# A change to a kernel

A Trainium2 kernel in Tile for eight cores. Each change is traced through the code before it is run; then its result is given, and at the end why.

## The inputs

From the reference program:

~~~python
kernel_name = 'mk_macaron_d1_jaxref_r8_93d57e'
_drawn_inputs = setup_float32
def setup_float32(seed: int=0):
    np.random.seed(seed)
    _w = jnp.asarray
    def _L0_attn_setup():
        import jax, jax.numpy as jnp
        import numpy as np
        B, L, IN_DIM = (4, 256, 128)
        H, D = (16, 64)
        OUT_DIM = 128
        key = jax.random.key(0)
        k1, k2, k3 = jax.random.split(key, 3)
        inputs = jax.random.normal(k1, (B, L, IN_DIM), dtype=jnp.float32)
        W_qkv = jax.random.normal(k2, (IN_DIM, 3 * H * D), dtype=jnp.float32) * IN_DIM ** (-0.5)
        W_out = jax.random.normal(k3, (H * D, OUT_DIM), dtype=jnp.float32) * (H * D) ** (-0.5)
        return {'inputs': inputs, 'W_qkv': W_qkv, 'W_out': W_out}
    _L0_attn_in = _L0_attn_setup()
    def _L0_ffn_setup():
        import jax, jax.numpy as jnp
        import numpy as np
        E, K = (8, 4)
        B, S, D = (4, 128, 128)
        H = D * 2 * 4 // 3
        def _swiglu(u, w1, w2, w3):
            h = jnp.einsum('...d,hd->...h', u, w1)
            v = jnp.einsum('...d,hd->...h', u, w2)
            return jnp.einsum('...h,dh->...d', jax.nn.sigmoid(h) * h * v, w3)
        key = jax.random.key(0)
        ks = jax.random.split(key, 9)
        std = 0.02
        return {'x': jax.random.normal(ks[0], (B, S, D), jnp.float32), 'Wg': jax.random.normal(ks[1], (E, D), jnp.float32) * std, 'routing_bias': jnp.zeros((E,), jnp.float32), 'W1': jax.random.normal(ks[2], (E, H, D), jnp.float32) * std, 'W2': jax.random.normal(ks[3], (E, H, D), jnp.float32) * std, 'W3': jax.random.normal(ks[4], (E, D, H), jnp.float32) * std, 'Ws1': jax.random.normal(ks[5], (H, D), jnp.float32) * std, 'Ws2': jax.random.normal(ks[6], (H, D), jnp.float32) * std, 'Ws3': jax.random.normal(ks[7], (D, H), jnp.float32) * std}
    _L0_ffn_in = _L0_ffn_setup()
    _d = {'L0_attn_inputs': _L0_attn_in['inputs'], 'L0_attn_W_qkv': _L0_attn_in['W_qkv'], 'L0_attn_W_out': _L0_attn_in['W_out'], 'L0_ffn_Wg': _L0_ffn_in['Wg'], 'L0_ffn_routing_bias': _L0_ffn_in['routing_bias'], 'L0_ffn_W1': _L0_ffn_in['W1'], 'L0_ffn_W2': _L0_ffn_in['W2'], 'L0_ffn_W3': _L0_ffn_in['W3'], 'L0_ffn_Ws1': _L0_ffn_in['Ws1'], 'L0_ffn_Ws2': _L0_ffn_in['Ws2'], 'L0_ffn_Ws3': _L0_ffn_in['Ws3']}
    _x0 = _d['L0_attn_inputs']
    _d['L0_attn_inputs'] = jax.random.normal(jax.random.fold_in(jax.random.key(0), 1), (4, 512, 128), dtype=_x0.dtype)
    del _x0
    return _d
def setup_float32(seed=0):
    import zlib
    import numpy as np
    out = dict(_drawn_inputs(seed))
    spreads = {'L0_ffn_routing_bias': (0.0, 0.8)}
    factors = {'L0_ffn_Wg': 8.0,
     'L0_ffn_W1': 8.0,
     'L0_ffn_W2': 8.0,
     'L0_ffn_W3': 8.0,
     'L0_ffn_Ws1': 6.105,
     'L0_ffn_Ws2': 6.013,
     'L0_ffn_Ws3': 6.045}
    for name, (base, spread) in spreads.items():
        noise = np.random.default_rng([zlib.crc32(name.encode()), seed]).standard_normal(out[name].shape)
        drawn = base * np.exp(spread * noise) if base else spread * noise
        out[name] = jnp.asarray(drawn.astype(out[name].dtype))
    for name, factor in factors.items():
        out[name] = (out[name] * factor).astype(out[name].dtype)
    return out
def setup_inputs():
    return {k: jnp.asarray(v).astype(jnp.bfloat16) for k, v in setup_float32(0).items()}
~~~

## The kernel

This version passes the check below. Lines that stand in the diff are not repeated here, as marked.

~~~python
import numpy as np
import concourse.bass as bass
import concourse.tile as tile
from concourse import mybir
from concourse.masks import make_identity
from concourse.libnrt import PhysicalAddress, get_dma_mask_from_physical
F32, BF16 = mybir.dt.float32, mybir.dt.bfloat16
# ... lines 8 to 327 stand in the diff
~~~

## The check

Each version is built for the chip and then run in the instruction-level simulator with its race detector on. The run must end, and the outputs must be finite and agree with the reference within bounds. A version can fail by a data race, a semaphore race, a deadlock, NaN or inf, wrong values, a read of memory that it has not written, or a refusal by the build. The simulator fills memory that was never written with NaN and refuses most reads of bytes that still belong to an earlier tile. Tile gives a tile its slot at its first write; tiles of one tag take their slots in the order in which the code first writes them, while other ready work may be reordered; a deadlock over slots is found when the kernel is built.

## Change 1, to the kernel above

~~~diff
--- before.py
+++ after.py
@@ -8,320 +8,468 @@
 ACT = mybir.ActivationFunctionType
 ALU = mybir.AluOpType
 AX = mybir.AxisListType
+ENG = mybir.EngineType
 GROUP = [list(range(8))]
 H = 341
 C = 114
-W1O, W2O, W3O, WTOT = 0, 342, 684, 684 + 384
+W3O, WP = 2 * C, 2 * C + 128
 def input_shard_spec():
     every = ("core_a", "core_b", "hbm")
     return {
-        "L0_attn_inputs": (("core_a", "core_b"), None, None),
+        "L0_attn_inputs": (("core_a", "core_b"), "hbm", None),
         "L0_attn_W_out": ("hbm", None),
         "L0_ffn_W1": (every, None, None),
         "L0_ffn_W2": (every, None, None),
         "L0_ffn_W3": (every, None, None),
     }
 def mask_table():
-    out = np.zeros((2, 128, 128), np.float32)
-    i = np.arange(64)
-    for h in range(2):
-        tok = np.concatenate([64 * h + i, 64 * (1 - h) + i])
-        out[h] = (tok[:, None] <= tok[None, :]).astype(np.float32)
-    return out
+    tok = np.concatenate([np.arange(0, 128, 2), np.arange(1, 128, 2)])
+    return (tok[:, None] <= tok[None, :]).astype(np.float32)
 def kernel(tc, ins, outs):
     nc = tc.nc
     ins = {k: v[tuple(slice(None) for _ in v.shape)] for k, v in ins.items()}
     out = outs[0][:, :, :]
     with (
         tc.sbuf_pool(name="const", bufs=1) as const,
-        tc.sbuf_pool(name="work", bufs=1) as work,
         tc.sbuf_pool(name="roll", bufs=2) as roll,
+        tc.psum_pool(name="ps", bufs=1) as ps,
     ):
-        every = const.tile([128, 8, WTOT], BF16, name="every")
-        xrecv = const.tile([128, 256], BF16, name="xrecv")
-        yrecv = const.tile([128, 256], BF16, name="yrecv")
-        orecv = const.tile([128, 8, 256], BF16, name="orecv")
+        k = Kernel()
+        k.tc, k.nc, k.ins, k.out, k.const, k.roll, k.ps = tc, nc, ins, out, const, roll, ps
+        k.every = [const.tile([128, 8, WP], BF16, name=f"every{c}") for c in range(3)]
+        k.xrecv = const.tile([128, 256], BF16, name="xrecv")
+        k.yrecv = const.tile([128, 256], BF16, name="yrecv")
+        k.orecv = const.tile([128, 8, 256], BF16, name="orecv")
         with tc.collective(
             replica_groups=GROUP,
-            shared_outs=[every[:], xrecv[:], yrecv[:], orecv[:]],
-            sems=4,
+            shared_outs=[e[:] for e in k.every] + [k.xrecv[:], k.yrecv[:], k.orecv[:]],
+            sems=6,
         ) as cc:
-            s_w, s_x, s_y, s_o = cc.sems
-            body(tc, nc, ins, out, const, work, roll, cc, every, xrecv, yrecv, orecv, s_w, s_x, s_y, s_o)
-def pair_send(tc, cc, dst, src, sem):
-    for arm in tc.SwitchCoreId([mybir.EngineType.Pool], n=128):
-        me = arm.pa.phys
-        to = PhysicalAddress.from_phys(me ^ 1)
-        mask = get_dma_mask_from_physical(me, me ^ 1)
-        cc.remote_dma(dst, src, remote_sem=sem, pid=to.pnc, routing_id=to.rid, dma_engine_mask=mask)
-    cc.wait_inc(sem, 16, acquire=[dst])
-def body(tc, nc, ins, out, const, work, roll, cc, every, xrecv, yrecv, orecv, s_w, s_x, s_y, s_o):
-    ident = const.tile([128, 128], BF16, name="ident")
-    make_identity(nc, ident[:])
-    eps = const.tile([128, 1], F32, name="eps")
-    nc.vector.memset(eps[:], 1e-5)
-    pid = nc.gpsimd.partition_id()
-    half = nc.gpsimd.snap(pid % 2)
-    x0 = const.tile([128, 2, 128], BF16, name="x0")
-    xv = ins["L0_attn_inputs"][0].rearrange("(t pb two p) d -> two pb p t d", t=2, pb=2, two=2, p=64)
-    for pb in range(2):
-        nc.gpsimd.dma_start(
-            out=x0[pb * 64:(pb + 1) * 64, :, :],
-            in_=xv[bass.ds(half, 1), pb].rearrange("o p t d -> (o p) t d"),
-        )
-    def load_ffn(w1, w2, w3, tag):
-        raw = []
-        for nm, w, eng in (("a", w1, nc.sync), ("b", w2, nc.scalar)):
-            r = const.tile([128, 3, 128], BF16, name=f"raw{nm}{tag}")
-            nc.vector.memset(r[64:96, 2, :], 0.0)
-            eng.dma_start(out=r[:, 0:2, :], in_=w[0:256, :].rearrange("(c p) d -> p c d", p=128))
-            eng.dma_start(out=r[0:85, 2, :], in_=w[256:341, :])
-            raw.append(r)
-        r = const.tile([128, 342], BF16, name=f"rawc{tag}")
-        nc.vector.memset(r[:, 340:342], 0.0)
-        nc.sync.dma_start(out=r[:, 0:341], in_=w3)
-        raw.append(r)
-        return raw
-    raw_e = load_ffn(ins["L0_ffn_W1"][0], ins["L0_ffn_W2"][0], ins["L0_ffn_W3"][0], "e")
-    raw_s = load_ffn(ins["L0_ffn_Ws1"], ins["L0_ffn_Ws2"], ins["L0_ffn_Ws3"], "s")
-    wg = const.tile([8, 128], BF16, name="wg")
-    nc.scalar.dma_start(out=wg[:], in_=ins["L0_ffn_Wg"])
-    biasb = const.tile([128, 8], BF16, name="biasb")
-    nc.scalar.dma_start(out=biasb[:], in_=ins["L0_ffn_routing_bias"].unsqueeze(0).to_broadcast([128, 8]))
-    wqkv = const.tile([128, 3, 512], BF16, name="wqkv")
-    wv = ins["L0_attn_W_qkv"].rearrange("d (t two c) -> two d t c", t=3, two=2)
-    nc.gpsimd.dma_start(out=wqkv[:], in_=wv[bass.ds(half, 1)].rearrange("o d t c -> (o d) t c"))
-    mask = const.tile([128, 128], BF16, name="mask")
-    table = nc.inline_tensor(mask_table().astype(mybir.dt.np(BF16)), name="causal_table")
-    nc.gpsimd.dma_start(out=mask[:], in_=table[:, :, :][bass.ds(half, 1)].rearrange("o k q -> (o k) q"))
-    wo = const.tile([128, 4, 128], BF16, name="wo")
-    nc.sync.dma_start(out=wo[:], in_=ins["L0_attn_W_out"].rearrange("(c p) d -> p c d", p=128))
-    vaug = const.tile([128, 4, 8, 65], BF16, name="vaug")
-    nc.gpsimd.memset(vaug[:, :, :, 64:65], 1.0)
-    mine = const.tile([128, WTOT], BF16, name="mine")
-    shared = const.tile([128, WTOT], BF16, name="shared")
-    wgT = const.tile([128, 8], BF16, name="wgT")
-    nc.gpsimd.memset(mine[:, W3O:], 0.0)
-    def prep(raw, dst, psum):
-        pa = psum.tile([128, 2, 342], BF16, name="pa")
-        for i in range(2):
-            for c, n in enumerate((128, 128, 86)):
-                nc.tensor.transpose(pa[:, i, c * 128:c * 128 + n], raw[i][0:n, c, :], ident[0:n, 0:n])
-        pb = psum.tile([128, 3, 128], BF16, name="pb")
-        for c in range(3):
-            nc.tensor.transpose(pb[0:C, c, :], raw[2][:, c * C:(c + 1) * C], ident[:])
-        nc.vector.tensor_copy(dst[:, 0:684], pa[:].rearrange("p i n -> p (i n)"))
-        nc.scalar.copy(dst[0:C, W3O:], pb[0:C].rearrange("p c n -> p (c n)"))
-    with tc.psum_pool(name="ps0", bufs=1) as ps0:
-        prep(raw_e, mine, ps0)
-        inc_w = cc.remote_dma_broadcast_einops(
-            every[:], mine[:], remote_sem=s_w, repeat="R p f -> S p R f")
-        cc.wait_inc(s_w, inc_w, acquire=[every[:]])
-        prep(raw_s, shared, ps0)
-        pg = ps0.tile([128, 8], BF16, name="pg")
-        nc.tensor.transpose(pg[:], wg[:], ident[0:8, 0:8])
-        nc.vector.tensor_copy(wgT[:], pg[:])
-    def layernorm(x, tag):
-        st = work.tile([128, 2, 6], F32, name=f"st{tag}")
-        mv = work.tile([128, 2, 2], F32, name=f"mv{tag}")
-        rs = work.tile([128, 2], F32, name=f"rs{tag}")
-        xn = work.tile([128, 2, 128], BF16, name=f"xn{tag}")
+            k.cc = cc
+            k.s_w, (k.s_x, k.s_y, k.s_o) = cc.sems[0:3], cc.sems[3:6]
+            with tc.manual_schedule(engines={ENG.PE, ENG.Activation, ENG.DVE, ENG.Pool, ENG.SP}):
+                k.run()
+class Kernel:
+    def bank(self, name, dt=F32):
+        return self.ps.tile([128, 512], dt, name=name, bufs={"A": 4, "B": 2, "C": 2}[name])
+    def pair_send(self, dst, src, sem):
+        for arm in self.tc.SwitchCoreId([ENG.Pool], n=128):
+            me = arm.pa.phys
+            to = PhysicalAddress.from_phys(me ^ 1)
+            mask = get_dma_mask_from_physical(me, me ^ 1)
+            self.cc.remote_dma(dst, src, remote_sem=sem, pid=to.pnc, routing_id=to.rid, dma_engine_mask=mask)
+        self.cc.wait_inc(sem, 16, acquire=[dst])
+    def ln_stats(self, x, tag):
+        nc, const = self.nc, self.const
+        st = const.tile([128, 2, 6], F32, name=f"st{tag}")
+        mv = const.tile([128, 2, 2], F32, name=f"mv{tag}")
+        rs = const.tile([128, 2], F32, name=f"rs{tag}")
         for t in range(2):
             nc.vector.bn_stats(out=st[:, t, :], in_=x[:, t, :])
+        for t in range(2):
             nc.vector.bn_aggr(out=mv[:, t, :], in_=st[:, t, :])
-        nc.scalar.activation(out=rs[:], in_=mv[:, :, 1], func=ACT.Sqrt, bias=eps[:])
-        nc.vector.reciprocal(out=rs[:], in_=rs[:])
+        nc.scalar.activation(out=rs[:], in_=mv[:, :, 1], func=ACT.Ln, bias=self.eps[:])
+        nc.scalar.activation(out=rs[:], in_=rs[:], func=ACT.Exp, scale=-0.5)
+        return mv, rs
+    def ln_apply(self, x, mv, rs, tag):
+        nc = self.nc
+        xn = self.const.tile([128, 2, 128], BF16, name=f"xn{tag}")
+        pt = self.bank("B", BF16)
         for t in range(2):
             nc.vector.tensor_scalar(
                 out=xn[:, t, :], in0=x[:, t, :], scalar1=mv[:, t, 0:1], scalar2=rs[:, t:t + 1],
                 op0=ALU.subtract, op1=ALU.mult)
-        return xn
-    def ffn(x, xout, tag):
-        xn = layernorm(x, tag)
-        with (
-            tc.psum_pool(name=f"pm{tag}", bufs=1) as pm,
-            tc.psum_pool(name=f"p1{tag}", bufs=2) as p1,
-            tc.psum_pool(name=f"p2{tag}", bufs=2) as p2,
-        ):
-            xT = work.tile([128, 256], BF16, name=f"xT{tag}")
-            pt = pm.tile([128, 256], BF16, name="misc")
-            for t in range(2):
-                nc.tensor.transpose(pt[:, t * 128:(t + 1) * 128], xn[:, t, :], ident[:])
-            nc.vector.tensor_copy(xT[:], pt[:])
-            gp = pm.tile([128, 2, 8], F32, name="misc")
-            for t in range(2):
-                nc.tensor.matmul(gp[:, t, :], lhsT=xT[:, t * 128:(t + 1) * 128], rhs=wgT[:], start=True, stop=True)
-            gate = work.tile([128, 2, 8], F32, name=f"gate{tag}")
+            nc.tensor.transpose(pt[:, t * 128:(t + 1) * 128], xn[:, t, :], self.ident[:])
+        return pt
+    def gate(self, xT, tag):
+        nc, const = self.nc, self.const
+        gp = self.bank("B")
+        for t in range(2):
+            nc.tensor.matmul(gp[:, t * 8:t * 8 + 8], lhsT=xT[:, t * 128:(t + 1) * 128], rhs=self.wgT[:],
+                             start=True, stop=True)
+        gate = const.tile([128, 2, 8], F32, name=f"gate{tag}")
+        nc.vector.tensor_tensor(
+            out=gate[:], in0=gp[:, 0:16].rearrange("p (t e) -> p t e", t=2),
+            in1=self.biasb[:].unsqueeze(1).to_broadcast([128, 2, 8]), op=ALU.add)
+        top = const.tile([128, 2, 8], F32, name=f"top{tag}")
+        ex = const.tile([128, 2, 8], F32, name=f"ex{tag}")
+        sel = const.tile([128, 2, 8], F32, name=f"sel{tag}")
+        for t in range(2):
+            nc.vector.max(out=top[:, t, :], in_=gate[:, t, :])
+        nc.vector.tensor_tensor(
+            out=ex[:], in0=gate[:], in1=top[:, :, 0:1].to_broadcast([128, 2, 8]), op=ALU.subtract)
+        th = const.tile([128, 2, 8], F32, name=f"th{tag}")
+        den = const.tile([128, 2, 8], F32, name=f"den{tag}")
+        nc.scalar.activation(out=th[:], in_=ex[:], func=ACT.Tanh, scale=0.5)
+        nc.vector.tensor_tensor(
+            out=sel[:], in0=gate[:], in1=top[:, :, 3:4].to_broadcast([128, 2, 8]), op=ALU.is_ge)
+        nc.vector.tensor_scalar(out=den[:], in0=th[:], scalar1=-1.0, scalar2=1.0, op0=ALU.mult, op1=ALU.add)
+        nc.vector.reciprocal(out=den[:], in_=den[:])
+        nc.vector.scalar_tensor_tensor(
+            out=ex[:], in0=th[:], scalar=1.0, in1=den[:], op0=ALU.add, op1=ALU.mult)
+        nc.vector.tensor_tensor(out=sel[:], in0=sel[:], in1=ex[:], op=ALU.mult)
+        tot = const.tile([128, 2], F32, name=f"tot{tag}")
+        nc.vector.tensor_reduce(out=tot[:], in_=sel[:], axis=AX.X, op=ALU.add)
+        nc.vector.reciprocal(out=tot[:], in_=tot[:])
+        return sel, tot
+    def wsl(self, e, c, lo, n, rows=128):
+        return self.shared[0:rows, c, lo:lo + n] if e < 0 else self.every[c][0:rows, e, lo:lo + n]
+    def h1(self, unit, xT):
+        h = self.bank("A")
+        for i, (e, c) in enumerate(unit):
+            self.nc.tensor.matmul(h[0:C, i * 256:(i + 1) * 256], lhsT=self.wsl(e, c, 0, C), rhs=xT[:],
+                                  start=True, stop=True)
+        n = len(unit) * 256
+        s = self.roll.tile([128, 512], BF16, name="s", bufs=4)
+        self.nc.scalar.activation(out=s[0:C, 0:n], in_=h[0:C, 0:n], func=ACT.Silu)
+        return s
+    def h2(self, unit, s, rhs):
+        h = self.bank("B")
+        for i, (e, c) in enumerate(unit):
+            self.nc.tensor.matmul(h[0:C, i * 256:(i + 1) * 256], lhsT=self.wsl(e, c, C, C), rhs=rhs(e),
+                                  start=True, stop=True)
+        n = len(unit) * 256
+        g = self.roll.tile([128, 512], BF16, name="g", bufs=4)
+        self.nc.vector.tensor_tensor(out=g[0:C, 0:n], in0=s[0:C, 0:n], in1=h[0:C, 0:n], op=ALU.mult)
+        return g
+    def w3(self, acc, g, i, e, c, first, last):
+        for t in range(2):
+            self.nc.tensor.matmul(
+                acc[:, t * 128:(t + 1) * 128], lhsT=g[0:C, i * 256 + t * 128:i * 256 + (t + 1) * 128],
+                rhs=self.wsl(e, c, W3O, 128, C), start=(first and t == 0), stop=last, skip_group_check=True)
+    def run(self):
+        nc, tc, cc, ins, const, roll = self.nc, self.tc, self.cc, self.ins, self.const, self.roll
+        nc.scalar.preload_act_table_set("natural_log_exp_and_others")
+        raw1 = {}
+        raw3 = {}
+        for s in "es":
+            for m in "12":
+                raw1[s + m] = const.tile([128, 3, 128], BF16, name=f"raw{s}{m}")
+                nc.vector.memset(raw1[s + m][96:128, 2, :], 0.0)
+            raw3[s] = const.tile([128, 3 * C], BF16, name=f"raw{s}3")
+            nc.vector.memset(raw3[s][:, 340:342], 0.0)
+        mine = [const.tile([128, WP], BF16, name=f"mine{c}") for c in range(3)]
+        for c in range(3):
+            nc.vector.memset(mine[c][96:128, W3O:], 0.0)
+        self.eps = const.tile([128, 1], F32, name="eps")
+        nc.vector.memset(self.eps[:], 1e-5)
+        def load_a(eng, key, w):
+            eng.dma_start(out=raw1[key][0:C, 0:2, :], in_=w[0:2 * C, :].rearrange("(c p) d -> p c d", p=C))
+        def load_b(eng, key, w):
+            eng.dma_start(out=raw1[key][0:C - 1, 2, :], in_=w[2 * C:H, :])
+        x0 = const.tile([128, 2, 128], BF16, name="x0")
+        load_a(nc.sync, "e1", ins["L0_ffn_W1"][0])
+        load_a(nc.scalar, "e2", ins["L0_ffn_W2"][0])
+        nc.sync.dma_start(out=raw3["e"][:, 0:H], in_=ins["L0_ffn_W3"][0])
+        nc.scalar.dma_start(out=x0[:], in_=ins["L0_attn_inputs"][0].rearrange("(p t) d -> p t d", t=2))
+        load_b(nc.sync, "e1", ins["L0_ffn_W1"][0])
+        load_b(nc.scalar, "e2", ins["L0_ffn_W2"][0])
+        load_a(nc.sync, "s1", ins["L0_ffn_Ws1"])
+        load_a(nc.sync, "s2", ins["L0_ffn_Ws2"])
+        nc.sync.dma_start(out=raw3["s"][:, 0:H], in_=ins["L0_ffn_Ws3"])
+        load_b(nc.sync, "s1", ins["L0_ffn_Ws1"])
+        load_b(nc.sync, "s2", ins["L0_ffn_Ws2"])
+        self.ident = ident = const.tile([128, 128], BF16, name="ident")
+        make_identity(nc, ident[:])
+        wg = const.tile([8, 128], BF16, name="wg")
+        nc.gpsimd.dma_start(out=wg[:], in_=ins["L0_ffn_Wg"])
+        self.biasb = const.tile([128, 8], BF16, name="biasb")
+        nc.gpsimd.dma_start(
+            out=self.biasb[:], in_=ins["L0_ffn_routing_bias"].unsqueeze(0).to_broadcast([128, 8]))
+        pid = nc.gpsimd.partition_id()
+        half = nc.gpsimd.snap(pid % 2)
+        pidv = nc.vector.partition_id()
+        halfv = nc.vector.snap(pidv % 2)
+        wqkv = const.tile([128, 3, 512], BF16, name="wqkv")
+        wv = ins["L0_attn_W_qkv"].rearrange("d (t two c) -> two d t c", t=3, two=2)
+        nc.gpsimd.dma_start(out=wqkv[:], in_=wv[bass.ds(half, 1)].rearrange("o d t c -> (o d) t c"))
+        mask = const.tile([128, 128], BF16, name="mask")
+        table = nc.inline_tensor(mask_table().astype(mybir.dt.np(BF16)), name="causal_table")
+        nc.sync.dma_start(out=mask[:], in_=table[:, :])
+        wo = const.tile([128, 4, 128], BF16, name="wo")
+        nc.sync.dma_start(out=wo[:], in_=ins["L0_attn_W_out"].rearrange("(c p) d -> p c d", p=128))
+        vaug = const.tile([128, 4, 8, 65], BF16, name="vaug")
+        self.shared = shared = const.tile([128, 3, WP], BF16, name="shared")
+        self.wgT = const.tile([128, 8], BF16, name="wgT")
+        def prep(s, c, dst):
+            pa = self.bank("A", BF16)
+            n = C if c < 2 else C
+            nc.tensor.transpose(pa[:, 0:n], raw1[s + "1"][0:n, c, :], ident[0:n, 0:n])
+            nc.tensor.transpose(pa[:, C:C + n], raw1[s + "2"][0:n, c, :], ident[0:n, 0:n])
+            pb = self.bank("C", BF16)
+            nc.tensor.transpose(pb[0:C, 0:128], raw3[s][:, c * C:(c + 1) * C], ident[:])
+            nc.vector.tensor_copy(dst[:, 0:W3O], pa[:, 0:W3O])
+            nc.scalar.copy(dst[0:C, W3O:], pb[0:C, 0:128])
+        def gather(c):
+            inc = cc.remote_dma_broadcast_einops(
+                self.every[c][:], mine[c][:], remote_sem=self.s_w[c], repeat="R p f -> S p R f")
+            return inc
+        incs = [0, 0, 0]
+        prep("e", 0, mine[0])
+        incs[0] = gather(0)
+        mv, rs = self.ln_stats(x0, "a")
+        prep("e", 1, mine[1])
+        incs[1] = gather(1)
+        pt = self.ln_apply(x0, mv, rs, "a")
+        prep("e", 2, mine[2])
+        incs[2] = gather(2)
+        xT = const.tile([128, 256], BF16, name="xTa")
+        nc.vector.tensor_copy(xT[:], pt[:, 0:256])
+        nc.gpsimd.memset(vaug[:, :, :, 64:65], 1.0)
+        for c in range(3):
+            cc.wait_inc(self.s_w[c], incs[c], acquire=[self.every[c][:]])
+        nc.scalar.preload_act_table_set("silu_and_others")
+        pg = self.bank("C", BF16)
+        nc.tensor.transpose(pg[:, 0:8], wg[:], ident[0:8, 0:8])
+        nc.vector.tensor_copy(self.wgT[:], pg[:, 0:8])
+        sel, tot = self.gate(xT, "a")
+        wt = const.tile([128, 2, 8], BF16, name="wta")
+        nc.vector.tensor_tensor(
+            out=wt[:], in0=sel[:], in1=tot[:].unsqueeze(2).to_broadcast([128, 2, 8]), op=ALU.mult)
+        for c in range(3):
+            prep("s", c, shared[:, c, :])
+        x1 = const.tile([128, 2, 128], F32, name="x1")
+        xw = const.tile([128, 8, 256], BF16, name="xw")
+        units = [[(-1, 0), (-1, 1)], [(-1, 2)]]
+        units += [[(e, c), (e + 1, c)] for c in range(3) for e in range(0, 8, 2)]
+        nu = len(units)
+        def rhs(e):
+            return xT[:] if e < 0 else xw[:, e, :]
+        acc = self.bank("C")
+        S, G = {}, {}
+        S[0] = self.h1(units[0], xT)
+        G[0] = self.h2(units[0], S[0], rhs)
+        S[1] = self.h1(units[1], xT)
+        G[1] = self.h2(units[1], S[1], rhs)
+        wqT, wkT = self.prep_g1(wqkv)
+        self.prep_g2(wqT, wkT)
+        S[2] = self.h1(units[2], xT)
+        def scale_x(e2):
+            pw = self.bank("B")
+            for i in range(2):
+                for t in range(2):
+                    nc.tensor.matmul(
+                        pw[:, i * 256 + t * 128:i * 256 + (t + 1) * 128],
+                        lhsT=wt[:, t, 2 * e2 + i:2 * e2 + i + 1].to_broadcast([128, 128]),
+                        rhs=ident[:], start=True, stop=True)
+            wb = roll.tile([128, 512], BF16, name="wb")
+            nc.scalar.copy(wb[:], pw[:])
             nc.vector.tensor_tensor(
-                out=gate[:], in0=gp[:], in1=biasb[:].unsqueeze(1).to_broadcast([128, 2, 8]), op=ALU.add)
-            top = work.tile([128, 2, 8], F32, name=f"top{tag}")
-            ex = work.tile([128, 2, 8], F32, name=f"ex{tag}")
-            sel = work.tile([128, 2, 8], F32, name=f"sel{tag}")
-            for t in range(2):
-                nc.vector.max(out=top[:, t, :], in_=gate[:, t, :])
-            nc.vector.tensor_tensor(
-                out=ex[:], in0=gate[:], in1=top[:, :, 0:1].to_broadcast([128, 2, 8]), op=ALU.subtract)
-            th = work.tile([128, 2, 8], F32, name=f"th{tag}")
-            den = work.tile([128, 2, 8], F32, name=f"den{tag}")
-            nc.scalar.activation(out=th[:], in_=ex[:], func=ACT.Tanh, scale=0.5)
-            nc.vector.tensor_scalar(out=den[:], in0=th[:], scalar1=-1.0, scalar2=1.0, op0=ALU.mult, op1=ALU.add)
-            nc.vector.reciprocal(out=den[:], in_=den[:])
-            nc.vector.scalar_tensor_tensor(
-                out=ex[:], in0=th[:], scalar=1.0, in1=den[:], op0=ALU.add, op1=ALU.mult)
-            nc.vector.tensor_tensor(
-                out=sel[:], in0=gate[:], in1=top[:, :, 3:4].to_broadcast([128, 2, 8]), op=ALU.is_ge)
-            nc.vector.tensor_tensor(out=sel[:], in0=sel[:], in1=ex[:], op=ALU.mult)
-            tot = work.tile([128, 2], F32, name=f"tot{tag}")
-            nc.vector.tensor_reduce(out=tot[:], in_=sel[:], axis=AX.X, op=ALU.add)
-            nc.vector.reciprocal(out=tot[:], in_=tot[:])
-            wt = work.tile([128, 2, 8], BF16, name=f"wt{tag}")
-            nc.vector.tensor_tensor(
-                out=wt[:], in0=sel[:], in1=tot[:].unsqueeze(2).to_broadcast([128, 2, 8]), op=ALU.mult)
-            xw = work.tile([128, 8, 256], BF16, name=f"xw{tag}")
-            for e2 in range(4):
-                pw = p2.tile([128, 2, 256], F32, name="p2")
-                for i in range(2):
-                    for t in range(2):
-                        nc.tensor.matmul(
-                            pw[:, i, t * 128:(t + 1) * 128],
-                            lhsT=wt[:, t, 2 * e2 + i:2 * e2 + i + 1].to_broadcast([128, 128]),
-                            rhs=ident[:], start=True, stop=True)
+                out=xw[:, 2 * e2:2 * e2 + 2, :], in0=wb[:].rearrange("p (e n) -> p e n", e=2),
+                in1=xT[:].unsqueeze(1).to_broadcast([128, 2, 256]), op=ALU.mult)
+        scale_x(0)
+        scale_x(1)
+        for u in range(2, nu + 2):
+            if u + 1 < nu:
+                S[u + 1] = self.h1(units[u + 1], xT)
+            if u < nu:
+                G[u] = self.h2(units[u], S[u], rhs)
+            if u in (2, 3):
+                scale_x(u)
+            v = u - 2
+            for i, (e, c) in enumerate(units[v]):
+                self.w3(acc, G[v], i, e, c, first=(v == 0 and i == 0), last=(v == nu - 1 and i == len(units[v]) - 1))
+        nc.scalar.preload_act_table_set("natural_log_exp_and_others")
+        nc.vector.scalar_tensor_tensor(
+            out=x1[:], in0=acc[:, 0:256].rearrange("p (t d) -> p t d", t=2), scalar=0.5, in1=x0[:],
+            op0=ALU.mult, op1=ALU.add)
+        mv, rs = self.ln_stats(x1, "b")
+        pt = self.ln_apply(x1, mv, rs, "b")
+        xall = const.tile([128, 512], BF16, name="xall")
+        xsend = const.tile([128, 256], BF16, name="xsend")
+        nc.vector.tensor_copy(
+            xsend[:].rearrange("p (j t q) -> p t j q", j=2, t=2),
+            pt[:, 0:256].rearrange("p (t j q) -> p t j q", t=2, j=2))
+        self.pair_send(self.xrecv[:], xsend[:], self.s_x)
+        nc.vector.tensor_copy(xall[:, bass.ds(halfv * 256, 256)], xsend[:])
+        nc.vector.tensor_copy(xall[:, bass.ds(256 - halfv * 256, 256)], self.xrecv[:])
+        uT = const.tile([128, 8, 512], BF16, name="uT")
+        onorm = const.tile([128, 4, 512], BF16, name="onorm")
+        oT = const.tile([128, 4, 4, 128], BF16, name="oT")
+        def u_mm(h, split=False):
+            p = self.bank("B")
+            nc.tensor.matmul(p[:], lhsT=self.G[:, h, :], rhs=xall[:], start=True, stop=True)
+            if split:
+                nc.scalar.copy(uT[:, h, 0:256], p[:, 0:256])
+                nc.vector.tensor_copy(uT[:, h, 256:512], p[:, 256:512])
+            else:
+                nc.vector.tensor_copy(uT[:, h, :], p[:])
+        def v_mm(b, eng):
+            p = self.bank("C")
+            nc.tensor.matmul(p[:], lhsT=xall[:, b * 128:(b + 1) * 128], rhs=wqkv[:, 2, :], start=True, stop=True)
+            dst, src = vaug[:, b, :, 0:64], p[:].rearrange("p (h f) -> p h f", h=8)
+            (nc.scalar.copy if eng == "a" else nc.vector.tensor_copy)(dst, src)
+        def unit(k):
+            a, j = 2 * (k // 5), k % 5
+            return {
+                0: [(a, 0, 0, 0)],
+                1: [(a, 1, 0, 1), (a, 3, 384, 3)],
+                2: [(a, 2, 0, 2), (a + 1, 2, 256, 2)],
+                3: [(a + 1, 0, 0, 0)],
+                4: [(a + 1, 1, 0, 1), (a + 1, 3, 384, 3)],
+            }[j]
+        P = {}
+        def scores(k):
+            s = self.bank("A")
+            for h, b, lo, t0 in unit(k):
+                w = 512 - 128 * t0
+                nc.tensor.matmul(s[:, lo:lo + w], lhsT=xall[:, b * 128:(b + 1) * 128], rhs=uT[:, h, 128 * t0:],
+                                 start=True, stop=True, skip_group_check=True)
+            p = roll.tile([128, 512], BF16, name="P", bufs=5)
+            nc.scalar.activation(out=p[:], in_=s[:], func=ACT.Exp, scale=0.125)
+            j = k % 5
+            if j in (0, 3):
+                nc.vector.tensor_tensor(out=p[:, 0:128], in0=p[:, 0:128], in1=mask[:], op=ALU.mult)
+            else:
+                pv = p[:].rearrange("p (j n) -> p j n", n=128)
+                d = pv[:, 0:4:3, :] if j != 2 else pv[:, 0:4:2, :]
+                eng = nc.vector if j == 2 else nc.gpsimd
+                eng.tensor_tensor(out=d, in0=d, in1=mask[:].unsqueeze(1).to_broadcast([128, 2, 128]), op=ALU.mult)
+            P[k] = p
+        O = {}
+        def pv_mm(k):
+            for h, b, lo, t0 in unit(k):
+                if h not in O:
+                    O[h] = self.bank("C")
+                    first = True
+                else:
+                    first = False
+                o = O[h][:, 0:260].rearrange("p (t f) -> p t f", t=4)
+                for t in range(t0, 4):
+                    nc.tensor.matmul(
+                        o[:, t, :], lhsT=P[k][:, lo + (t - t0) * 128:lo + (t - t0 + 1) * 128], rhs=vaug[:, b, h, :],
+                        start=(first and t == 0), stop=True, skip_group_check=True)
+            if k % 5 in (2, 4):
+                h = unit(k)[0][0]
+                o = O[h][:, 0:260].rearrange("p (t f) -> p t f", t=4)
+                r = roll.tile([128, 4], F32, name="r")
+                nc.vector.reciprocal(out=r[:], in_=o[:, :, 64])
                 nc.vector.tensor_tensor(
-                    out=xw[:, 2 * e2:2 * e2 + 2, :], in0=pw[:],
-                    in1=xT[:].unsqueeze(1).to_broadcast([128, 2, 256]), op=ALU.mult)
-            chunks = [(e, c) for e in range(-1, 8) for c in range(3)]
-            def wsl(e, lo, n, rows=128):
-                return shared[0:rows, lo:lo + n] if e < 0 else every[0:rows, e, lo:lo + n]
-            acc = pm.tile([128, 2, 128], F32, name="acc")
-            for k0 in range(0, 27, 4):
-                grp = chunks[k0:k0 + 4]
-                n = len(grp)
-                h1 = p1.tile([128, 4, 256], F32, name="h1")
-                for i, (e, c) in enumerate(grp):
-                    nc.tensor.matmul(h1[0:C, i, :], lhsT=wsl(e, W1O + c * C, C), rhs=xT[:], start=True, stop=True)
-                s = roll.tile([128, 4, 256], BF16, name="s", bufs=3)
-                nc.scalar.activation(out=s[0:C, 0:n, :], in_=h1[0:C, 0:n, :], func=ACT.Silu)
-                g = roll.tile([128, 4, 256], BF16, name="g", bufs=3)
-                for j in range(0, n, 2):
-                    m = min(2, n - j)
-                    h2 = p2.tile([128, 2, 256], F32, name="p2")
-                    for i in range(j, j + m):
-                        e, c = grp[i]
-                        nc.tensor.matmul(
-                            h2[0:C, i - j, :], lhsT=wsl(e, W2O + c * C, C),
-                            rhs=(xT[:] if e < 0 else xw[:, e, :]), start=True, stop=True)
-                    nc.vector.tensor_tensor(
-                        out=g[0:C, j:j + m, :], in0=s[0:C, j:j + m, :], in1=h2[0:C, 0:m, :], op=ALU.mult)
-                for i, (e, c) in enumerate(grp):
-                    k = k0 + i
-                    for t in range(2):
-                        nc.tensor.matmul(
-                            acc[:, t, :], lhsT=g[0:C, i, t * 128:(t + 1) * 128],
-                            rhs=wsl(e, W3O + c * 128, 128, C),
-                            start=(k == 0 and t == 0), stop=(k == 26), skip_group_check=True)
-            nc.vector.scalar_tensor_tensor(
-                out=xout[:], in0=acc[:], scalar=0.5, in1=x[:], op0=ALU.mult, op1=ALU.add)
-    x1 = work.tile([128, 2, 128], F32, name="x1")
-    ffn(x0, x1, "a")
-    x2 = work.tile([128, 2, 128], F32, name="x2")
-    xn = layernorm(x1, "b")
-    xall = work.tile([128, 4, 2, 64], BF16, name="xall")
-    xsend = work.tile([128, 256], BF16, name="xsend")
-    qT = work.tile([128, 4, 512], BF16, name="qT")
-    kT = work.tile([128, 4, 512], BF16, name="kT")
-    with tc.psum_pool(name="pq", bufs=1) as pq:
-        pt = pq.tile([128, 256], BF16, name="ptb")
-        for t in range(2):
-            nc.tensor.transpose(pt[:, t * 128:(t + 1) * 128], xn[:, t, :], ident[:])
-        nc.vector.tensor_copy(xsend[:], pt[:])
-        nc.scalar.copy(xall[:, :, 0, :], pt[:].rearrange("p (b i) -> p b i", b=4))
-        pair_send(tc, cc, xrecv[:], xsend[:], s_x)
-        nc.vector.tensor_copy(xall[:, :, 1, :], xrecv[:].rearrange("p (b i) -> p b i", b=4))
-        xflat = xall[:].rearrange("p b w i -> p (b w i)")
-        n = 0
-        def evac(dst, src):
-            nonlocal n
-            (nc.vector.tensor_copy if n % 2 else nc.scalar.copy)(dst, src)
-            n += 1
-        for c in range(4):
-            for which, dst in ((0, qT), (1, kT)):
-                p = pq.tile([128, 512], F32, name="pq", bufs=6)
-                nc.tensor.matmul(p[:], lhsT=wqkv[:, which, c * 128:(c + 1) * 128], rhs=xflat, start=True, stop=True)
-                evac(dst[:, c, :], p[:])
-            p = pq.tile([128, 512], F32, name="pq", bufs=6)
-            nc.tensor.matmul(
-                p[:], lhsT=xall[:, c].rearrange("p w i -> p (w i)"), rhs=wqkv[:, 2, :], start=True, stop=True)
-            evac(vaug[:, c, :, 0:64], p[:].rearrange("p (h f) -> p h f", h=8))
-    onorm = work.tile([128, 4, 512], BF16, name="onorm")
-    oT = work.tile([128, 4, 512], BF16, name="oT")
-    OFF = (0, 512, 1024, 896)
-    with (
-        tc.psum_pool(name="psS", bufs=2) as psS,
-        tc.psum_pool(name="psO", bufs=2) as psO,
-    ):
-        for h in range(8):
-            c, a = h // 2, (h % 2) * 64
-            S = psS.tile([128, 1536], F32, name="S")
-            for b in range(4):
-                w = 512 - 128 * b
+                    out=onorm[:, :, h * 64:(h + 1) * 64], in0=o[:, :, 0:64],
+                    in1=r[:].unsqueeze(2).to_broadcast([128, 4, 64]), op=ALU.mult)
+        def o_turn(c):
+            p = self.bank("B", BF16)
+            for t in range(4):
+                nc.tensor.transpose(p[:, t * 128:(t + 1) * 128], onorm[:, t, c * 128:(c + 1) * 128], ident[:])
+            for s in range(2):
+                nc.vector.tensor_copy(
+                    oT[:, c, 2 * s:2 * s + 2, :].rearrange("p t (j q) -> p j t q", j=2),
+                    p[:, s * 256:(s + 1) * 256].rearrange("p (j t q) -> p j t q", j=2, t=2))
+        def y_mm(y, c):
+            for st in range(4):
                 nc.tensor.matmul(
-                    S[:, OFF[b]:OFF[b] + w], lhsT=kT[a:a + 64, c, b * 128:(b + 1) * 128],
-                    rhs=qT[a:a + 64, c, b * 128:512], start=True, stop=True, skip_group_check=True)
-            P = roll.tile([128, 1280], BF16, name="P", bufs=3)
-            nc.scalar.activation(out=P[:], in_=S[:, 0:1280], func=ACT.Exp, scale=0.125)
-            mb = mask[:].unsqueeze(1).to_broadcast([128, 2, 128])
-            d1 = P[:, 0:1024].rearrange("p (j n) -> p j n", j=2)[:, :, 0:128]
-            nc.vector.tensor_tensor(out=d1, in0=d1, in1=mb, op=ALU.mult)
-            d2 = P[:, 896:1152].rearrange("p (j n) -> p j n", j=2)
-            nc.gpsimd.tensor_tensor(out=d2, in0=d2, in1=mb, op=ALU.mult)
-            o = psO.tile([128, 4, 65], F32, name="o")
-            for t in range(4):
-                for b in range(t + 1):
-                    lo = OFF[b] + (t - b) * 128
-                    nc.tensor.matmul(
-                        o[:, t, :], lhsT=P[:, lo:lo + 128], rhs=vaug[:, b, h, :],
-                        start=(b == 0), stop=(b == t), skip_group_check=True)
-            r = roll.tile([128, 4], F32, name="r")
-            nc.vector.reciprocal(out=r[:], in_=o[:, :, 64])
-            nc.vector.tensor_tensor(
-                out=onorm[:, :, h * 64:(h + 1) * 64], in0=o[:, :, 0:64],
-                in1=r[:].unsqueeze(2).to_broadcast([128, 4, 64]), op=ALU.mult)
-    with tc.psum_pool(name="psY", bufs=1) as psY:
-        for c in range(4):
-            pt = psY.tile([128, 512], BF16, name="pto", bufs=2)
-            for t in range(4):
-                nc.tensor.transpose(pt[:, t * 128:(t + 1) * 128], onorm[:, t, c * 128:(c + 1) * 128], ident[:])
-            nc.vector.tensor_copy(
-                oT[:, c, :].rearrange("p (w b i) -> p w b i", w=2, b=4),
-                pt[:].rearrange("p (b w i) -> p w b i", w=2, b=4))
-        oTv = oT[:].rearrange("p c (w u i) -> p c w u i", w=2, u=2)
-        ysend = work.tile([128, 256], BF16, name="ysend")
-        x1y = work.tile([128, 2, 128], F32, name="x1y")
-        for who in (1, 0):
-            y = psY.tile([128, 2, 128], F32, name="y", bufs=2)
-            for u in range(2):
-                for c in range(4):
-                    nc.tensor.matmul(
-                        y[:, u, :], lhsT=oTv[:, c, who, u, :], rhs=wo[:, c, :],
-                        start=(c == 0), stop=(c == 3), skip_group_check=True)
-            if who:
-                nc.vector.tensor_copy(ysend[:], y[:].rearrange("p u d -> p (u d)"))
-                pair_send(tc, cc, yrecv[:], ysend[:], s_y)
+                    y[:, st * 128:(st + 1) * 128], lhsT=oT[:, c, st, :], rhs=wo[:, c, :],
+                    start=(c == 0 and st == 0), stop=(c == 3), skip_group_check=True)
+        u_mm(0, split=True)
+        u_mm(1, split=True)
+        scores(0)
+        scores(1)
+        v_mm(0, "v")
+        v_mm(1, "v")
+        scores(2)
+        v_mm(2, "v")
+        v_mm(3, "v")
+        u_mm(2)
+        y = None
+        for k in range(3, 24):
+            if k < 20:
+                scores(k)
+            if k - 3 < 20:
+                pv_mm(k - 3)
+            if k in (3, 6, 8, 11, 13):
+                u_mm({3: 3, 6: 4, 8: 5, 11: 6, 13: 7}[k])
+            if k in (10, 15, 20):
+                o_turn({10: 0, 15: 1, 20: 2}[k])
+            if k == 21:
+                y = self.bank("A")
+                for c in range(3):
+                    y_mm(y, c)
+        o_turn(3)
+        y_mm(y, 3)
+        ysend = const.tile([128, 256], BF16, name="ysend")
+        x1y = const.tile([128, 2, 128], F32, name="x1y")
+        x2 = const.tile([128, 2, 128], F32, name="x2")
+        nc.vector.tensor_copy(ysend[:], y[:, bass.ds(256 - halfv * 256, 256)])
+        self.pair_send(self.yrecv[:], ysend[:], self.s_y)
+        nc.vector.tensor_tensor(
+            out=x1y[:].rearrange("p t d -> p (t d)"), in0=y[:, bass.ds(halfv * 256, 256)],
+            in1=x1[:].rearrange("p t d -> p (t d)"), op=ALU.add)
+        nc.vector.tensor_tensor(
+            out=x2[:], in0=x1y[:], in1=self.yrecv[:].rearrange("p (t d) -> p t d", t=2), op=ALU.add)
+        mv, rs = self.ln_stats(x2, "c")
+        nc.scalar.preload_act_table_set("silu_and_others")
+        pt = self.ln_apply(x2, mv, rs, "c")
+        xT2 = const.tile([128, 256], BF16, name="xTc")
+        nc.vector.tensor_copy(xT2[:], pt[:, 0:256])
+        chunks = [(e, c) for e in range(-1, 8) for c in range(3)]
+        units = [chunks[i:i + 2] for i in range(0, 27, 2)]
+        nu = len(units)
+        def rhs2(e):
+            return xT2[:]
+        ysum = const.tile([128, 2, 128], F32, name="ysum")
+        xo = const.tile([128, 2, 128], BF16, name="xo")
+        w2 = const.tile([128, 2, 8], F32, name="wtc")
+        accs = {}
+        def finish(e):
+            a = accs[e][:, 0:256].rearrange("p (t d) -> p t d", t=2)
+            if e < 0:
+                nc.vector.scalar_tensor_tensor(
+                    out=ysum[:], in0=a, scalar=0.5, in1=x2[:], op0=ALU.mult, op1=ALU.add)
+            elif e < 6:
+                wy = roll.tile([128, 2, 128], F32, name="wy", bufs=3)
+                for t in range(2):
+                    nc.scalar.activation(out=wy[:, t, :], in_=a[:, t, :], func=ACT.Copy, scale=w2[:, t, e:e + 1])
+                nc.gpsimd.tensor_tensor(out=ysum[:], in0=ysum[:], in1=wy[:], op=ALU.add)
             else:
-                nc.vector.tensor_tensor(out=x1y[:], in0=y[:], in1=x1[:], op=ALU.add)
-        nc.vector.tensor_tensor(
-            out=x2[:], in0=x1y[:], in1=yrecv[:].rearrange("p (u d) -> p u d", u=2), op=ALU.add)
-    xo = work.tile([128, 2, 128], BF16, name="xo")
-    ffn(x2, xo, "c")
-    inc_o = cc.remote_dma_broadcast_einops(
-        orecv[:], xo[:].rearrange("p t d -> p (t d)"), remote_sem=s_o, repeat="R p f -> S p R f")
-    cc.wait_inc(s_o, inc_o, acquire=[orecv[:]])
-    ov = out.rearrange("g (t pb two p) d -> two pb p g t d", t=2, pb=2, two=2, p=64)
-    rv = orecv[:].rearrange("p (g two) (t d) -> p two g t d", two=2, t=2)
-    i = 0
-    for two in range(2):
-        for pb in range(2):
-            for t in range(2):
-                (nc.sync if i % 2 else nc.scalar).dma_start(
-                    out=ov[two, pb, :, :, t, :], in_=rv[pb * 64:(pb + 1) * 64, two, :, t, :])
-                i += 1
+                dst = xo if e == 7 else ysum
+                for t in range(2):
+                    nc.vector.scalar_tensor_tensor(
+                        out=dst[:, t, :], in0=a[:, t, :], scalar=w2[:, t, e:e + 1], in1=ysum[:, t, :],
+                        op0=ALU.mult, op1=ALU.add)
+        S, G = {}, {}
+        S[0] = self.h1(units[0], xT2)
+        sel, tot = self.gate(xT2, "c")
+        nc.vector.tensor_scalar(out=tot[:], in0=tot[:], scalar1=0.5, scalar2=None, op0=ALU.mult)
+        nc.vector.tensor_tensor(
+            out=w2[:], in0=sel[:], in1=tot[:].unsqueeze(2).to_broadcast([128, 2, 8]), op=ALU.mult)
+        for u in range(0, nu + 2):
+            if u + 1 < nu:
+                S[u + 1] = self.h1(units[u + 1], xT2)
+            if u < nu:
+                G[u] = self.h2(units[u], S[u], rhs2)
+            v = u - 2
+            if v >= 0:
+                for i, (e, c) in enumerate(units[v]):
+                    if c == 0:
+                        accs[e] = self.bank("C")
+                    self.w3(accs[e], G[v], i, e, c, first=(c == 0), last=(c == 2))
+                    if c == 2:
+                        finish(e)
+        inc_o = cc.remote_dma_broadcast_einops(
+            self.orecv[:], xo[:].rearrange("p t d -> p (t d)"), remote_sem=self.s_o, repeat="R p f -> S p R f")
+        cc.wait_inc(self.s_o, inc_o, acquire=[self.orecv[:]])
+        ov = self.out.rearrange("g (two p t) d -> p (g two) (t d)", two=2, t=2)
+        nc.sync.dma_start(out=ov[:, 0:4, :], in_=self.orecv[:, 0:4, :])
+        nc.scalar.dma_start(out=ov[:, 4:8, :], in_=self.orecv[:, 4:8, :])
+    def prep_g1(self, wqkv):
+        nc = self.nc
+        res = []
+        for m in range(2):
+            p = self.bank("A", BF16)
+            for c in range(4):
+                nc.tensor.transpose(p[:, c * 128:(c + 1) * 128], wqkv[:, m, c * 128:(c + 1) * 128], self.ident[:])
+            w = self.const.tile([128, 4, 128], BF16, name=f"wT{m}")
+            (nc.scalar.copy if m else nc.vector.tensor_copy)(w[:].rearrange("p c d -> p (c d)"), p[:])
+            res.append(w)
+        return res
+    def prep_g2(self, wqT, wkT):
+        nc = self.nc
+        self.G = self.const.tile([128, 8, 128], BF16, name="G")
+        for a in range(2):
+            p = self.bank("A")
+            for c in range(4):
+                nc.tensor.matmul(
+                    p[:, c * 128:(c + 1) * 128], lhsT=wqT[a * 64:(a + 1) * 64, c, :],
+                    rhs=wkT[a * 64:(a + 1) * 64, c, :], start=True, stop=True, skip_group_check=True)
+            dst = self.G[:, a:8:2, :]
+            (nc.scalar.copy if a else nc.vector.tensor_copy)(dst, p[:].rearrange("p (c d) -> p c d", c=4))
~~~

### Trace

1. Hunks in order.
 - Constants and `mask_table`: one 128×128 mask, even tokens then odd.
 - Input spec: the sequence is split over "hbm".
 - Collective: three `every{c}` buffers, six semaphores, and `manual_schedule` on five engines.
 - PSUM: one pool with tags A (4), B (2) and C (2).
 - FFN helpers `h1`, `h2`, `w3`, `gate`, `ln_stats`, `ln_apply`.
 - `run`: loads, three gathers, first FFN, pair exchange, attention through `G` and `uT`, units of packed scores, `pv_mm`, `o_turn`, `y_mm`, second FFN, output.

2. Space. Tags A, B and C hold 4+2+2 = 8 slots, each [128,512] F32 = 2 KiB, so 8 banks of 8. In SBUF, `every` takes 3·8·356·2 = 17,088 bytes per partition, and the other tiles are a few KiB each, far below about 208 KiB.

3. Weight padding. `load_a` fills rows 0:114 of chunks 0 and 1. `load_b` fills rows 0:113 of chunk 2 (341−228 = 113). Row 113 comes from `memset(raw1[s + m][96:128, 2, :], 0.0)`, written before the load. For `raw3`, column 341 is zeroed by the memset of 340:342, and the DMA then writes 0:341. Is any unwritten row of `mine` broadcast? Columns 0:228 are copied on all 128 partitions. Columns 228:356 get rows 0:114 from `pb`, and rows 96:128 had zeros first, so every byte is written. `shared` leaves W3 rows 114:128 unwritten, but `wsl(e, c, W3O, 128, C)` reads only rows 0:114.

4. Semaphores. Each gather has its own `s_w[c]`, and `s_x`, `s_y`, `s_o` are each used once. Does one wait mix increments? None shares a semaphore, and each receive buffer is written by one exchange only.

5. First FFN slots. `acc` holds one C slot through the loop, and no other C tile is first written until `v_mm`. `s` and `g` have 4 buffers: at trip u=2, S[3] and G[2] are made and G[0] is consumed; at u=7, S[8] is not made (nu = 14 gives other limits below). Correction of that count: units are 2 + 3·4 = 14, so the last `h1` is at u=12 and the tail trips 14 and 15 consume G[12] and G[13]. At most three `g` tiles are live, under 4. `scale_x(2)` and `scale_x(3)` write xw[4:8] at u=2 and 3; the reads are by units 4 and 5 (e=4, e=6, c=0) at u=4 and 5. Units 2 and 3 read e=0..3, written by the two calls before the loop. No use precedes its write.
 In `acc`, only the first matmul has start; the t=1 columns then find clear bits and overwrite. That is the legal one-start idiom.

6. Token order. `x0` holds token 2p+t. `xsend` orders columns (j t q), giving block j tokens 128j+2q+t: evens, then odds, as in `mask_table`. `o_turn` undoes it to (t, j q). The other half of `xall` is at `256 - halfv * 256`. The layouts agree.

7. Scores through `G`. `prep_g2` forms Wq Wkᵀ for head 2c+a and stores it at `G[:, a:8:2, :]`; `u_mm` gives Gᵀx, and `lhsT=xall` block b then yields key·query. The two 64-row halves write different A tiles, hence different banks. `u_mm(split=True)` lets ScalarE and VectorE read the same bank: is that a collision? The tracker serializes two engines on one bank.

8. Attention slots. P has 5 buffers, and P[k] needs pv_mm(k−5), issued at trip k−2, before `scores(k)`. C tiles: `v_mm(0..3)`, then O[0], O[1] and so on. O[0] ends at unit 2, where O[1] begins; O[1] ends at unit 4, and O[2] begins at unit 5. Two slots suffice, so no cycle appears. `o_turn(0)`, `(1)` and `(2)` run at trips 10, 15 and 20, after their heads finish at trips 7, 12 and 17; `o_turn(3)` comes after trip 22.

9. Accumulation flags in `pv_mm`. The flag is `start=(first and t == 0)` inside `for t in range(t0, 4)`.
 - k=0: unit `(0, 0, 0, 0)`; O[0] is new, t runs 0..3, and t=0 has start. The bank's bits are cleared and t=1..3 overwrite. Correct.
 - k=1: b=1 (t=1..3) and b=3 (t=3) accumulate. Correct.
 - k=2: `(a, 2, 0, 2), (a + 1, 2, 256, 2)`. O[0] gets b=2. O[1] is new, so first is True, but t0=2 gives t=2,3, so start is False for both.
 - k=3: `(1, 0, 0, 0)`: h is already in O, first is False, start is False even at t=0.
 - k=4: again first is False.
 So O[1] never has a start matmul; the same holds for O[3], O[5] and O[7].

10. Does something leave those bits clear? The C slot of O[1] was last held by a `v_mm` tile, written in all 512 columns with `start=True`. The Trainium skill's PSUM page says a matmul without the first flag adds wherever an earlier matmul left the bit set, and that VectorE and ScalarE writes do not touch bits. The evacuation therefore clears nothing. No memset precedes the group. O[1] is added onto the old V projection, in the 64 numerator columns and in column 64, the denominator.
 For O[3], the two slots alternate, so its slot last held O[1], and it adds that head's numerators and denominators; O[5] and O[7] pile up further. The quotient in `onorm` becomes a blend of several odd heads. `skip_group_check=True` turns off the group check. The old bytes are finite, so no NaN is forced; a denominator near zero could at most arise in O[1].

11. Could that be refused as a read of another tile's bytes? The accumulation reads old contents through its destination, not through an operand, and all 260 columns are written before `reciprocal` reads them. The printed lines leave refusal possible, but wrong numbers are the direct result.

12. Remaining places. `y_mm` starts at c=0, st=0, and the other column ranges overwrite. In the second FFN each `accs[e]` starts at c=0, and two C slots hold e and e+1. `finish` writes `ysum` first at e=-1; GpSimd touches only SBUF there. `ov` merges (g two) with fitting strides. Nothing else stands out.

13. Weighing: the missing start on odd heads is certain on every schedule and on all cores, and it corrupts half of the heads. The forecast is finite wrong values, with a refusal of the stale accumulation as the second possibility.

Verdict before the run: it gives wrong values (chance of passing: 4 in 100).

### Result

The version read memory that it had not written, or went out of bounds.

~~~text
concourse.bass_interp.WorkerFailure: Worker process crashed during simulation: 1 (exit code 1), 2 (exit code 1), 4 (exit code 1), 5 (exit code 1), 6 (exit code 1), 7 (exit code 1), 8 (exit code 1)
Worker 1 raised RuntimeError: Attempt to read data for psum tensor C_742 (id: 69) accessed memory that's potentially conflicting with
- C_706 (line 54, id: 62)
(The other workers' errors are in this exception's `raised`, and on stderr.)
~~~

## Trying a fix

Steps 9 and 10 found this, and step 11 left the refusal possible. Counting PSUM tiles from 1, id 62 (`C_706`) is the `v_mm(3)` tile and id 69 (`C_742`) is `O[1]`, whose first matmul has `t0=2`. The start must go with that matmul.

~~~diff
--- before.py
+++ after.py
@@ -339,5 +339,5 @@
                     nc.tensor.matmul(
                         o[:, t, :], lhsT=P[k][:, lo + (t - t0) * 128:lo + (t - t0 + 1) * 128], rhs=vaug[:, b, h, :],
-                        start=(first and t == 0), stop=True, skip_group_check=True)
+                        start=(first and t == t0), stop=True, skip_group_check=True)
             if k % 5 in (2, 4):
                 h = unit(k)[0][0]
~~~

For each odd head the t=2 matmul now clears the bank's bits. Then t=3 overwrites, the next unit overwrites t=0 and t=1 and adds to t=2 and t=3. Even heads keep their start, since their `t0` is 0. No tile, slot or count changes. The remaining risk is a second fault in code after `O[1]` that this run never reached, such as the output projection, the second exchange or the second FFN; a recount of these finds none. Chance of passing: 85 in 100.

The patched version passed the check.

The pass confirms that the missing start on the odd heads was the fault, and that nothing behind it in the code fails the check; the patched version was not run on a chip. The patch cures it: the flag now goes to the first matmul of each new O tile. It adds no wait, tile or slot, gives up no part of the change, and the code shows no other place to mend.

## Why change 1 failed

The deciding rule joins two things. The check refuses most reads of bytes that still belong to an earlier tile. A matmul without start adds to its destination wherever a written-bit is set, by the Trainium skill's PSUM page, and so reads it. The first matmul issued into a new tile therefore has to carry start where an earlier tile left bits set and the new tile has not first been set to zero.

The original kernel was protected by `start=(b == 0)` for each t. A chip would be harmed: the same page says that such a matmul adds onto stale data and raises no error, so the odd heads would be wrong (not run).

The trace in hindsight. Steps 9 and 10 reached the real cause, and their slot history holds. Step 11 drew the wrong conclusion from a true remark: "The accumulation reads old contents through its destination, not through an operand". It left a refusal possible but put it second. Adding where a bit is set is a read of the earlier tile's bytes, as the message's "Attempt to read data for psum tensor" confirms.

The same step's remark that all 260 columns are written before `reciprocal` is beside the point, because the first O[1] matmul already reads. Step 13 then ranked wrong values above refusal, although the run stops before any output can be compared.

Step 5 is loosely worded: "at u=7, S[8] is not made" is false, as its own correction admits, since nu is 14. Step 10's aside that a denominator near zero could arise only in O[1] is too strong, since O[3], O[5] and O[7] would add onto that same sum.

To carry over. When a change reorders an accumulation so that it no longer begins at its first column block, check that the first matmul issued into each new PSUM tile carries start. If it does not, nothing has zeroed the new tile, and an earlier tile left the slot's bits set, forecast a refused read of that tile's bytes rather than wrong values under this checker.
